# A change to a kernel

A Trainium2 kernel in raw Bass. Each change is traced through the code before it is run; then its result is given, and at the end why.

## The inputs

From the reference program:

~~~python
kernel_name = 'mk_seq_postln_d1_jaxref_r4_386a6e'
_drawn_inputs = setup_inputs
def setup_inputs(seed: int=0):
    np.random.seed(seed)
    _w = jnp.asarray
    def _L0_attn_setup():
        import jax, jax.numpy as jnp
        import numpy as np
        B, N, D = (2, 1024, 512)
        H, DH, W = (8, 128, 128)
        SCALE = 8.0
        def _l2norm(t):
            return t / jnp.maximum(jnp.linalg.norm(t, axis=-1, keepdims=True), 1e-12)
        key = jax.random.key(seed)
        ks = jax.random.split(key, 5)
        return {'x': jax.random.normal(ks[0], (B, N, D), jnp.float32), 'Wq': jax.random.normal(ks[1], (H * DH, D), jnp.float32) * 0.02, 'Wkv': jax.random.normal(ks[2], (2 * H * DH, D), jnp.float32) * 0.02, 'q_scale': jnp.ones((DH,), jnp.float32), 'k_scale': jnp.ones((DH,), jnp.float32), 'Wg': jax.random.normal(ks[3], (H, D), jnp.float32) * 0.02, 'bg': jnp.zeros((H,), jnp.float32), 'Wo': jax.random.normal(ks[4], (D, H * DH), jnp.float32) * 0.02}
    _L0_attn_in = _L0_attn_setup()
    def _L0_ffn_setup():
        import jax, jax.numpy as jnp
        import numpy as np
        B, S, DIM = (2, 512, 512)
        INTER = 256
        E = 8
        K = 2
        N_SHARED = 1
        ROUTE_SCALE = 1.0
        key = jax.random.key(seed)
        ks = jax.random.split(key, 8)
        s_in = 1.0 / np.sqrt(DIM)
        s_hid = 1.0 / np.sqrt(INTER)
        return {'x': jax.random.normal(ks[0], (B, S, DIM), dtype=jnp.float32), 'gate_w': jax.random.normal(ks[1], (E, DIM), dtype=jnp.float32) * s_in, 'w1': jax.random.normal(ks[2], (E, INTER, DIM), dtype=jnp.float32) * s_in, 'w2': jax.random.normal(ks[3], (E, DIM, INTER), dtype=jnp.float32) * s_hid, 'w3': jax.random.normal(ks[4], (E, INTER, DIM), dtype=jnp.float32) * s_in, 'ws1': jax.random.normal(ks[5], (N_SHARED * INTER, DIM), dtype=jnp.float32) * s_in, 'ws2': jax.random.normal(ks[6], (DIM, N_SHARED * INTER), dtype=jnp.float32) * s_hid, 'ws3': jax.random.normal(ks[7], (N_SHARED * INTER, DIM), dtype=jnp.float32) * s_in}
    _L0_ffn_in = _L0_ffn_setup()
    _d = {'L0_attn_x': _L0_attn_in['x'], 'L0_attn_Wq': _L0_attn_in['Wq'], 'L0_attn_Wkv': _L0_attn_in['Wkv'], 'L0_attn_q_scale': _L0_attn_in['q_scale'], 'L0_attn_k_scale': _L0_attn_in['k_scale'], 'L0_attn_Wg': _L0_attn_in['Wg'], 'L0_attn_bg': _L0_attn_in['bg'], 'L0_attn_Wo': _L0_attn_in['Wo'], 'L0_ffn_gate_w': _L0_ffn_in['gate_w'], 'L0_ffn_w1': _L0_ffn_in['w1'], 'L0_ffn_w2': _L0_ffn_in['w2'], 'L0_ffn_w3': _L0_ffn_in['w3'], 'L0_ffn_ws1': _L0_ffn_in['ws1'], 'L0_ffn_ws2': _L0_ffn_in['ws2'], 'L0_ffn_ws3': _L0_ffn_in['ws3']}
    _x0 = _d['L0_attn_x']
    _d['L0_attn_x'] = jax.random.normal(jax.random.fold_in(jax.random.key(seed), 1), (4, 1024, 512), dtype=_x0.dtype)
    del _x0
    return _d
def setup_inputs(seed=0):
    import zlib
    import numpy as np
    out = dict(_drawn_inputs(seed))
    spreads = {'L0_attn_q_scale': (1.0, 0.6), 'L0_attn_k_scale': (1.0, 0.6), 'L0_attn_bg': (0.0, 0.8)}
    factors = {'L0_attn_Wq': 2.705, 'L0_attn_Wg': 5.837}
    for name, (base, spread) in spreads.items():
        noise = np.random.default_rng([zlib.crc32(name.encode()), seed]).standard_normal(out[name].shape)
        drawn = base * np.exp(spread * noise) if base else spread * noise
        out[name] = jnp.asarray(drawn.astype(out[name].dtype))
    for name, factor in factors.items():
        out[name] = (out[name] * factor).astype(out[name].dtype)
    return out
~~~

## The kernel

This version passes the check below. Parts that the changes do not touch are left out, as marked.

~~~python
from contextlib import ExitStack
import concourse.bass as bass
from concourse import mybir
ALU = mybir.AluOpType
ACT = mybir.ActivationFunctionType
F32 = mybir.dt.float32
F32R = mybir.dt.float32r
U32 = mybir.dt.uint32
I32 = mybir.dt.int32
AX_X = mybir.AxisListType.X
P = 128
D = 512
DC = D // P
H = 8
T = 4096
NT = T // P
# ... lines 17 to 19 left out
I = 256
# ... lines 21 to 23 left out
GRP = 512
HPG = GRP // P
NX = (2 * T + E * (P - 1)) // P
NX += NX % 2
S1 = 22
POOL_SPLITS = 2
NQ = NX + NT
NSC = 2 * NT
def block_kernel(nc, x, xT, wqkvT, woT, wgT, bg, qs, ks, gateT, w13T, w2T, out):
    x2_d = nc.dram_tensor("x2_d", [T, D], F32, kind="Internal").ap()
    slot_d = nc.dram_tensor("slot_d", [NX * P, 2], F32, kind="Internal").ap()
    eo_d = nc.dram_tensor("eo_d", [2 * T + NX * P, D], F32, kind="Internal").ap()
    z_d = nc.dram_tensor("z_d", [T, D], F32, kind="Internal").ap()
    with ExitStack() as ctx:
        def sem(name):
            return ctx.enter_context(nc.semaphore(name))
        def sbuf(stack, name, shape, dt=F32):
            return stack.enter_context(nc.sbuf_tensor(name, shape, dt))
        bank = [ctx.enter_context(nc.psum_tensor(f"bank{i}", [P, GRP], F32)) for i in range(8)]
        psA, psS, psT, psO, psY = bank[0:2], bank[2:4], bank[4:6], bank[6], bank[7]
# ... lines 44 to 47 left out
        bn6 = sbuf(ctx, "bn6", [P, 6])
# ... lines 49 to 57 left out
        sa = ExitStack()
        wh = sbuf(sa, "wh", [P, DC, 3 * H * P], F32R)
        wl = sbuf(sa, "wl", [P, DC, 3 * H * P], F32R)
        sw = ExitStack()
        passing = sbuf(sw, "passing", [P, 4, DC, GRP])
        sw.close()
        woh = sbuf(sa, "woh", [P, H, D], F32R)
        wol = sbuf(sa, "wol", [P, H, D], F32R)
# ... lines 66 to 76 left out
        xr = sbuf(sa, "xr", [P, 2, D])
# ... lines 78 to 102 left out
        sa.close()
        sb = ExitStack()
        s3 = ExitStack()
        ga = sbuf(s3, "ga", [P, 2, 2, D])
        gb = sbuf(s3, "gb", [P, 2, 2, D])
        zl = sbuf(s3, "zl", [P, 2, 2, D])
        oo = sbuf(s3, "oo", [P, 2, D])
        ve2 = sbuf(s3, "ve2", [P, 2])
        mv2 = sbuf(s3, "mv2", [P, 2, 2, 2])
        rs2 = sbuf(s3, "rs2", [P, 2, 2])
        nm2 = sbuf(s3, "nm2", [P, 2, 2])
        s3.close()
        s1 = ExitStack()
        wide_t = [sbuf(s1, f"r{n}", [P, NT, E]) for n in range(7)]
        r_m = sbuf(s1, "r_m", [P, NT])
        rev = sbuf(s1, "rev", [P, NT, E])
        tri = sbuf(s1, "tri", [P, P])
        ones = sbuf(s1, "ones", [P, P])
        carry = sbuf(s1, "carry", [P, E, NT])
        tot = sbuf(s1, "tot", [P, E, NT])
        inc = sbuf(s1, "inc", [P, E, NT])
        small = sbuf(s1, "small", [P, 6, E])
        small_i = sbuf(s1, "small_i", [P, 2, E], I32)
        jx = sbuf(s1, "jx", [P, NX, E])
        used = 4 * (11 * NT * E + NT + 2 * P + 8 * E + NX * E)
        sbuf(s1, "to_the_last_two_experts", [P, ((E - 2) * IC * GRP * 4 - used) // 4])
        fs = sbuf(s1, "fs", [P, DC, GRP])
        s1.close()
        w2e = sbuf(sb, "w2e", [P, E, IC, GRP])
        sh13h = sbuf(sb, "sh13h", [P, DC, GRP], F32R)
        sh13l = sbuf(sb, "sh13l", [P, DC, GRP], F32R)
        sh2 = sbuf(sb, "sh2", [P, IC, GRP])
        bx = sbuf(sb, "bx", [P, 2, D])
        bh = sbuf(sb, "bh", [P, 2, DC, P], F32R)
        bl = sbuf(sb, "bl", [P, 2, DC, P], F32R)
        gg = sbuf(sb, "gg", [P, 2, I])
        gT = sbuf(sb, "gT", [P, 2, IC, P])
        eo = sbuf(sb, "eo", [P, 2, D])
# ... lines 141 to 146 stand in the diff
        wg_in = sem("wg_in")
        small_in = sem("small_in")
        consts = sem("consts")
        kv_clear = sem("kv_clear")
        ident0 = sem("ident0")
        w_in = [sem(f"w_in{i}") for i in range(6)]
        w_hi = sem("w_hi")
        w_lo = sem("w_lo")
        wg_split = sem("wg_split")
        qks_s = sem("qks_s")
        xt_in = [sem(f"xt_in{i}") for i in range(2)]
        xr_in = [sem(f"xr_in{i}") for i in range(2)]
        x_hi = sem("x_hi")
        x_lo = sem("x_lo")
        proj = sem("proj")
        sq_s = sem("sq_s")
        ss_s = sem("ss_s")
        ssmax_s = sem("ssmax_s")
        rn_s = sem("rn_s")
        scaled = sem("scaled")
        z_half = sem("z_half")
        z_read = sem("z_read")
        ez_s = sem("ez_s")
        v_s = sem("v_s")
        tr_s = sem("tr_s")
        trev = sem("trev")
        sim_s = sem("sim_s")
        mask_s = sem("mask_s")
        masked = sem("masked")
        nmx_s = sem("nmx_s")
# ... lines 177 to 191 left out
        x2_s = sem("x2_s")
        x2t_s = sem("x2t_s")
        x2_hi = sem("x2_hi")
        x2_lo = sem("x2_lo")
        lg_s = sem("lg_s")
        lg_read = sem("lg_read")
        x2_out = [sem(f"x2_out{i}") for i in range(2)]
        rt = sem("rt")
        rt_exp = sem("rt_exp")
        tok0 = sem("tok0")
        tok_zero = sem("tok_zero")
        b_const = sem("b_const")
        counts = sem("counts")
        slots_s = sem("slots_s")
        scat = sem("scat")
        tok_in = sem("tok_in")
        tok_turned = sem("tok_turned")
        idx_s = sem("idx_s")
        fs_in = sem("fs_in")
        f_hi = sem("f_hi")
        f_lo = sem("f_lo")
        sh2_in = sem("sh2_in")
        w2_in = sem("w2_in")
        bx_in = [sem(f"bx_in{i}") for i in range(2)]
        bxg_in = [sem(f"bxg_in{i}") for i in range(2)]
        idxc_s = sem("idxc_s")
        dstc_s = sem("dstc_s")
        tx_s = sem("tx_s")
        bx_hi = sem("bx_hi")
# ... lines 221 to 226 stand in the diff
        tg_s = sem("tg_s")
        gt_s = sem("gt_s")
        eo_s = sem("eo_s")
        res_s2 = sem("res_s2")
        wres_s = sem("wres_s")
        eo_out = [sem(f"eo_out{i}") for i in range(2)]
        exo_out = [sem(f"exo_out{i}") for i in range(2)]
        g_in = [sem(f"g_in{i}") for i in range(2)]
        z_in = [sem(f"z_in{i}") for i in range(2)]
        y_s = sem("y_s")
        fbn = sem("fbn")
        fmv = sem("fmv")
        fve = sem("fve")
        frs = sem("frs")
        fnm = sem("fnm")
        o_s = sem("o_s")
        o_out = [sem(f"o_out{i}") for i in range(2)]
        turns = {e.engine: sem(f"turns{n}") for n, e in enumerate((nc.sync, nc.gpsimd, nc.vector, nc.tensor))}
        block = ctx.enter_context(nc.Block())
        PROJ = ["q0", "z", "k0", "q1", "k1", "v0", "v1"]
        QKV_COLS = {"q0": 0, "k0": H * P, "q1": GRP, "k1": H * P + GRP, "v0": 2 * H * P, "v1": 2 * H * P + GRP}
        PROJ_QK = ["q0", "k0", "q1", "k1"]
        W_LOADS = ["q0", "k0", "q1", "k1", "v0", "v1"]
        def projected(s, name):
            return 7 * s + PROJ.index(name) + 1
        NW = 8
        def in_steps(eng, step):
            for s in range(4):
                step(s, s % 2)
# ... lines 256 to 261 left out
        def settled(eng):
            eng.sem_inc(turns[eng.engine], 1)
        def stages(s, middle):
            return (middle or s < NT), (middle or 1 <= s <= NT), (middle or 2 <= s <= NT + 1), (middle or s >= 3)
        def kind(q):
            return None if q < 0 or q >= NQ else "ex" if S1 <= q < S1 + NX else "sh"
        def row(q, q0):
            return q - S1 if kind(q0) == "ex" else q if q0 < S1 else q - NX
        def shape_of(q):
            return ([kind(q + k) for k in range(-4, 4)], min(q, 8), q < 2 * E, q < 2 * E - 2,
                    max(-12, q - S1) if q < S1 else 0, max(0, min(q - S1 - NX, 5)))
        def taken(q, q0):
            return (res_s2 if kind(q0) == "sh" else wres_s), row(q, q0) + 1
        def stored(q, q0):
            n = row(q, q0) - q0 % 2 if kind(q0) == "sh" else row(q, q0) - q0 % 2
            return (eo_out if kind(q0) == "sh" else exo_out)[q0 % 2], 8 * n + 16
        def tile_steps(eng, step):
            q = 0
            while q < NQ:
                n = 1
                while q + 2 * n < NQ and all(shape_of(q + k) == shape_of(q + 2 * n + k) for k in range(2)):
                    n += 1
                if n > 1:
                    with eng.Fori(q // 2, q // 2 + n) as i:
                        step(2 * i, q, i)
                        step(2 * i + 1, q + 1, i)
                else:
                    step(q, q, q // 2)
                    step(q + 1, q + 1, q // 2)
                q += 2 * n
            step(NQ, NQ, NQ // 2)
        PAIRS = NT // 2
        FIRST = S1 + NX
# ... lines 295 to 300 stand in the diff
            eng.wait_ge(lg_read, NT)
            for q in x2_out:
                eng.wait_ge(q, 16 * NT // 2)
        @block.sync
        def _(sp):
            sp.dma_start(xt[:, 0, :, :], xT[:, 0:P].rearrange("(c p) n -> p c n", p=P)).then_inc(xt_in[0], 16)
            for n in range(NW):
                if n >= 6:
                    sp.wait_ge(w_lo, n - 5)
                if n < 6:
                    c0 = [0, H * P, GRP, H * P + GRP, 2 * H * P, 2 * H * P + GRP][n]
                    src = wqkvT[:, c0:c0 + GRP].rearrange("(c p) n -> p c n", p=P)
                else:
                    src = woT[(n - 6) * HPG * P:(n - 5) * HPG * P, :].rearrange("(c p) n -> p c n", p=P)
                sp.dma_start(stage[n % 6], src).then_inc(w_in[n % 6], 16)
            def weights(e, n, part):
                if part == 0 and not (isinstance(n, int) and n == 0):
                    sp.wait_ge(f_lo, n)
                    settled(sp)
                c = slice(part * DC // 2, (part + 1) * DC // 2)
                src = w13T[bass.ds(e, 1), :, :].rearrange("a (c p) n -> p (a c) n", p=P)
                sp.dma_start(fs[:, c, :], src[:, c, :]).then_inc(fs_in, 16)
            def load(q, q0):
                sp.dma_start(bx[:, q0 % 2, :], x2_d[bass.ds(row(q, q0) * P, P), :]).then_inc(bx_in[q0 % 2], 16)
            def load_residual(q, q0):
                if q0 >= 2:
                    sp.wait_ge(*stored(q - 2, q0 - 2))
                    settled(sp)
                sp.dma_start(eo[:, q0 % 2, :], x2_d[bass.ds(row(q, q0) * P, P), :]).then_inc(res_in[q0 % 2], 16)
            def step(s, par, middle=False):
# ... lines 331 to 342 left out
                if middle or s + 1 < NT:
                    if middle or s >= 1:
                        sp.wait_ge(x_lo, s)
                        settled(sp)
                    sp.dma_start(xt[:, 1 - par, :, :],
                                 xT[:, bass.ds((s + 1) * P, P)].rearrange("(c p) n -> p c n", p=P))\
                      .then_inc(xt_in[1 - par], 16)
                if out_on:
                    w = s - 2
                    sp.wait_ge(x2_s, w + 1)
                    settled(sp)
                    sp.dma_start(x2_d[bass.ds(w * P, P), :], xr[:, par, :]).then_inc(x2_out[par], 16)
                if proj_on:
                    if middle or s >= 2:
                        sp.wait_ge(x2_out[par], 16 * (s // 2) if not middle else 8 * (s - par))
                        settled(sp)
                        sp.wait_ge(x2t_s, s - 1)
                        settled(sp)
                    sp.dma_start(xr[:, par, :], x[bass.ds(s * P, P), :]).then_inc(xr_in[par], 16)
            in_steps(sp, step)
            phase_a_over(sp)
            for part in range(2):
                weights(0, 1, part)
            def combine(c, c0):
                b = c0 % 2
                if c0 < PAIRS:
                    if c0 >= 2:
                        sp.wait_ge(y_s, 2 * c - 2)
                        settled(sp)
                    for dst, src in ((ga, eo_d), (gb, eo_d[T:2 * T, :])):
                        sp.dma_start(dst[:, b, :, :],
                                     src[bass.ds(c * 2 * P, 2 * P), :].rearrange("(t p) n -> p t n", p=P))\
                          .then_inc(g_in[b], 16)
                if c0 >= 2:
                    for k in range(2):
# ... lines 378 to 384 stand in the diff
            def step(q, q0, half):
                par = q0 % 2
                if kind(q0 + 2) == "sh":
                    sp.wait_ge(tx_s, q + 1)
                    settled(sp)
# ... lines 390 to 397 stand in the diff
                    e = q0 - (S1 - 9)
                    if e == 0:
                        sp.wait_ge(slots_s, 1)
                    if e == E - 2:
                        sp.wait_ge(f_lo, E + 1)
                    sp.dma_start(w2e[:, e, :, :], w2T[e, :, :].rearrange("(c p) n -> p c n", p=P)).then_inc(w2_in, 16)
                if q0 == FIRST + 1:
                    for i in range(2):
                        sp.wait_ge(exo_out[i], 16 * NX // 2)
                    sp.wait_ge(eo_s, FIRST)
# ... lines 408 to 414 stand in the diff
                      .then_inc(eo_out[1 - par], 16)
                if q0 == S1 - 4:
                    sp.wait_ge(scat, 16 * NSC)
# ... lines 418 to 424 stand in the diff
                sp.wait_ge(q, 16 * NT // 2)
        @block.gpsimd
        def _(pool):
            def split_x(s, par, first=False):
                pool.wait_ge(xt_in[par], 8 * (s - par) + 16)
                if not first:
                    pool.wait_ge(proj, 7 * (s - 1))
                settled(pool)
                pool.tensor_copy(xh[:, par, :, :], xt[:, par, :, :]).then_inc(x_hi, 1)
                pool.wait_ge(x_hi, s + 1)
                pool.tensor_tensor(xl[:, par, :, :], xt[:, par, :, :], xh[:, par, :, :].bitcast(F32), ALU.subtract)\
                    .then_inc(x_lo, 1)
            split_x(0, 0, first=True)
            pool.memset(ident[:, :], 0.0).then_inc(ident0, 1)
            pool.memset(nhalf[:, :], -0.5).then_inc(consts, 1)
            pool.memset(mask[:, :, :, :], 0.0).then_inc(ident0, 1)
            pool.memset(prevm[:, :], 0.0).then_inc(ident0, 1)
            pool.memset(flag[:, :], 0.0).then_inc(ident0, 1)
            pool.iota(rec[:, :, :, 0], pattern=[[P, NT], [T, 2]], base=0, channel_multiplier=1,
                      allow_small_or_imprecise_dtypes=True).then_inc(consts, 1)
            empty = slot_f[:, :, :].rearrange("p a j -> p (a j)").rearrange("p (j a) -> p j a", a=2)
            pool.iota(empty[:, :, 0], pattern=[[1, NX]], base=2 * T, channel_multiplier=NX,
                      allow_small_or_imprecise_dtypes=True).then_inc(tok0, 1)
            pool.memset(empty[:, :, 1], 0.0).then_inc(tok0, 1)
            pool.wait_ge(tok0, 2)
            pool.dma_start(slot_d.rearrange("(p j) a -> p j a", p=P), empty).then_inc(tok_zero, 16)
            pool.wait_ge(ident0, 4)
            pool.affine_select(out=ident[:, :], in_=ident[:, :], compare_op=ALU.not_equal, fill=1.0, base=0,
                               pattern=[[-1, P]], channel_multiplier=1).then_inc(consts, 1)
            for slot in range(2):
# ... lines 455 to 482 left out
            def normalise(u, g):
                pool.wait_ge(gs_s, 2 * u + g + 1)
                pool.wait_ge(exp_s, 2 * u + g + 1)
                pool.tensor_tensor(pp[:, g * HPG:(g + 1) * HPG, :], pp[:, g * HPG:(g + 1) * HPG, :],
                                   gs[:, g * HPG:(g + 1) * HPG].unsqueeze(2).to_broadcast([P, HPG, 2 * P]),
# ... lines 488 to 511 left out
            in_steps(pool, step)
            phase_a_over(pool)
            def scatter_records():
                pool.wait_ge(tok_zero, 16)
                pool.wait_ge(slots_s, 1)
                for i in range(NT):
                    for k in range(2):
                        pool.indirect_dma_start(out=slot_d,
                                                out_offset=bass.IndirectOffsetOnAxis(slot_u[:, k, i:i + 1], 0),
                                                in_=rec[:, i, k, :], in_offset=None).then_inc(scat, 16)
            def gather(q, q0):
                par = q0 % 2
                pool.wait_ge(tx_s, q - 1)
                settled(pool)
                pool.tensor_copy(idxc[:, par, :], idx_u[:, bass.ds(row(q, q0), 1)]).then_inc(idxc_s, 1)
                pool.wait_ge(idxc_s, row(q, q0) + 1)
                settled(pool)
                pool.indirect_dma_start(out=bx[:, par, :], out_offset=None, in_=x2_d,
                                        in_offset=bass.IndirectOffsetOnAxis(idxc[:, par, :], 0)).then_inc(bxg_in[par], 16)
            def scatter_results(q, q0):
                par = q0 % 2
                if q0 >= S1 + 2:
                    pool.wait_ge(*stored(q - 2, q0 - 2))
                    settled(pool)
                pool.tensor_copy(dstc[:, par, :], dst_u[:, bass.ds(row(q, q0), 1)]).then_inc(dstc_s, 1)
                pool.wait_ge(*taken(q, q0))
                settled(pool)
                pool.wait_ge(dstc_s, row(q, q0) + 1)
                settled(pool)
                pool.indirect_dma_start(out=eo_d, out_offset=bass.IndirectOffsetOnAxis(dstc[:, par, :], 0),
# ... lines 542 to 547 stand in the diff
                if q0 % 2 and q0 < 2 * POOL_SPLITS:
                    e = bass.ds(half, 1)
                    pool.wait_ge(f_hi, half + 2)
                    settled(pool)
                    pool.tensor_tensor(w13l[:, e, :, :].rearrange("p a c n -> p (a c) n"), fs[:, :, :],
                                       w13h[:, e, :, :].rearrange("p a c n -> p (a c) n").bitcast(F32),
                                       ALU.subtract).then_inc(f_lo, 1)
                if q0 == 2 * POOL_SPLITS:
                    scatter_records()
                if kind(q0 + 3) == "ex":
                    if q0 + 3 == S1:
                        pool.wait_ge(idx_s, 1)
                    gather(q + 3, q0 + 3)
                if q0 >= 1 and kind(q0 - 1) == "ex":
                    scatter_results(q - 1, q0 - 1)
                if combining(q0):
                    combine(q - FIRST - 1, q0 - FIRST - 1)
            tile_steps(pool, step)
            for c in LATER:
                combine(c, c)
        @block.scalar
        def _(act):
            act.dma_start(wgs[:, 0, :, :], wgT.rearrange("(c p) n -> p c n", p=P)).then_inc(wg_in, 16)
            act.dma_start(wgs[:, 1, :, :], gateT.rearrange("(c p) n -> p c n", p=P)).then_inc(wg_in, 16)
            act.dma_start(bgb[:, :], bg.partition_broadcast(P)).then_inc(small_in, 16)
            act.dma_start(qks[:, :], qs.rearrange("(p a) -> p a", a=1)).then_inc(small_in, 16)
            act.dma_start(ksc[:, :], ks.rearrange("(p a) -> p a", a=1)).then_inc(small_in, 16)
            def weight_high(n):
                act.wait_ge(w_in[n % 6], 16 * (n // 6 + 1))
                if n < 6:
                    c0 = QKV_COLS[W_LOADS[n]]
                    dst = wh[:, :, c0:c0 + GRP]
# ... lines 580 to 590 left out
            def split_b(q, q0):
                par = q0 % 2
                act.wait_ge(tx_s, q + 1)
                if q0 >= 2:
                    act.wait_ge(h_s, q - 1)
                act.activation(bh[:, par, :, :], bank[par][:, :], ACT.Copy).then_inc(bx_hi, 1)
# ... lines 597 to 611 left out
            def exps(u, g):
                act.wait_ge(nmx_s, 2 * u + g + 1)
                for h in range(g * HPG, (g + 1) * HPG):
                    ins = act.activation(pp[:, h, :], pp[:, h, :], ACT.Exp, bias=nmx[:, h:h + 1],
# ... lines 616 to 660 left out
                if attn_on:
                    p_T(u, 0, u_first)
                    o_high(u, 0, u_first)
                if proj_on and not first:
                    v_copy(s, 0, par, attn_on)
                if attn_on:
                    p_T(u, 1, False)
                    o_high(u, 1, u_first)
                if not middle and s == NT:
                    split_w(sh13h[:, :, :], 0)
                    split_b(0, 0)
                if out_on:
                    act.wait_ge(x2t_s, w + 1)
                    if middle or w >= 1:
                        act.wait_ge(lg_s, w)
                    act.activation(x2h[:, :, :], psT[0][:, :], ACT.Copy).then_inc(x2_hi, 1)
                if proj_on:
                    v_copy(s, 1, par, attn_on)
                    act.wait_ge(z_read, s + 1)
                    if attn_on:
                        act.wait_ge(gden_s, 2 * s)
                    act.activation(ez[:, :], zb[:, :], ACT.Exp, scale=-1.0).then_inc(ez_s, 1)
            in_steps(act, step)
            phase_a_over(act)
            act.wait_ge(rt, 3)
            act.activation(wide_t[1][:, :, :], wide_t[0][:, :, :], ACT.Exp).then_inc(rt_exp, 1)
            def combine(c, c0):
                if 2 <= c0 <= PAIRS + 1:
                    b = c0 % 2
                    act.wait_ge(fnm, c - 1)
# ... lines 691 to 697 stand in the diff
                if q0 + 1 < NQ:
                    split_b(q + 1, q0 + 1)
                if q0 >= 1:
                    act.wait_ge(tg_s, q)
                    if q0 >= 3:
                        act.wait_ge(eo_s, q - 2)
                    act.activation(gT[:, 1 - par, :, :], bank[4 + 1 - par][:, 0:I], ACT.Copy).then_inc(gt_s, 1)
                if q0 < NQ:
                    act.wait_ge(h_s, q + 1)
                    if q0 >= 2:
                        act.wait_ge(tg_s, q - 1)
                    act.activation(gg[:, par, :], bank[2 + par][:, 0:I], ACT.Silu).then_inc(sil_s, 1)
                if q0 >= 1 and kind(q0 - 1) == "ex":
                    act.wait_ge(eo_s, q)
                    act.wait_ge(*stored(q - 3, q0 - 3))
                    act.activation(eo[:, 1 - par, :], bank[6 + 1 - par][:, :], ACT.Copy,
                                   scale=slot_w[:, bass.ds(row(q - 1, q0 - 1), 1)]).then_inc(wres_s, 1)
                if par and q0 < 2 * E:
                    split_w(w13h[:, bass.ds(half, 1), :, :].rearrange("p a c n -> p (a c) n"), half + 1)
                if combining(q0):
                    combine(q - FIRST - 1, q0 - FIRST - 1)
            tile_steps(act, step)
            for c in LATER:
                combine(c, c)
        @block.tensor
        def _(pe):
            def turn_tokens(q, q0):
                par = q0 % 2
                landed = bxg_in if kind(q0) == "ex" else bx_in
                pe.wait_ge(landed[par], 8 * (row(q, q0) - par) + 16)
                if q0 >= 2:
                    pe.wait_ge(bx_lo, q - 1)
                for c in range(DC):
                    mm = pe.transpose(bank[par][:, c * P:(c + 1) * P], bx[:, par, c * P:(c + 1) * P], ident[:, :])
                mm.then_inc(tx_s, 1)
            def expert_at(j):
                settled(pe)
                return nc.values_load(expert_of[0:1, bass.ds(j, 1)], engines=[mybir.EngineType.PE], min_val=0,
                                      max_val=E - 1, skip_runtime_bounds_check_because="it is a count cut off at E - 1")
            def hidden(q, q0):
# ... lines 738 to 743 left out
                if q0 == S1:
                    pe.wait_ge(f_lo, U)
                if kind(q0) == "ex":
                    e = expert_at(row(q, q0))
                    hi, lo = (w[:, bass.ds(e, 1), :, :].rearrange("p a c n -> p (a c) n") for w in (w13h, w13l))
                else:
                    hi, lo = sh13h[:, :, :], sh13l[:, :, :]
                for c in range(DC):
                    for k, (a, b) in enumerate(((bh, hi), (bh, lo), (bl, hi))):
                        mm = pe.matmul(bank[2 + par][:, :], a[:, par, c, :], b[:, c, :], start=(c == 0 and k == 0),
                                       stop=(c == DC - 1 and k == 2))
                mm.then_inc(h_s, 1)
            def turn_g(q, q0):
# ... lines 757 to 760 left out
                for m in range(IC):
                    mm = pe.transpose(bank[4 + par][:, m * P:(m + 1) * P], gg[:, par, m * P:(m + 1) * P], ident[:, :])
                mm.then_inc(tg_s, 1)
            def expert_out(q, q0):
# ... lines 765 to 772 left out
                if q0 == S1:
                    pe.wait_ge(w2_in, 16 * E)
                if kind(q0) == "ex":
                    w2 = w2e[:, bass.ds(expert_at(row(q, q0)), 1), :, :].rearrange("p a c n -> p (a c) n")
                else:
                    w2 = sh2[:, :, :]
                for m in range(IC):
                    mm = pe.matmul(bank[6 + par][:, :], gT[:, par, m, :], w2[:, m, :], start=(m == 0), stop=(m == IC - 1))
                mm.then_inc(eo_s, 1)
            def count_choices():
                pe.wait_ge(b_const, 7)
                pe.wait_ge(rt, M_STEP)
                for n, sums in enumerate((tri, ones)):
                    pe.matmul(bank[7][:, n * NT * E:(n + 1) * NT * E], sums[:, :],
# ... lines 787 to 948 left out
            def step(q, q0, half):
                if q0 == S1 - 3:
                    pe.wait_ge(tok_in, 16)
                    pe.wait_ge(gt_s, S1 - 4)
                    for n in range(2):
                        pe.transpose(bank[SLOT_BANK][:, I + n * NX:I + (n + 1) * NX], slot_t[:, :, n], ident[0:NX, 0:NX])\
                          .then_inc(tok_turned, 1)
                if q0 + 1 < NQ:
# ... lines 957 to 959 left out
                if 1 <= q0 < NQ:
# ... lines 961 to 967 left out
        def _(dve):
            dve.memset(vv[:, 1, :, :], 0.0).then_inc(kv_clear, 1)
            def weight_low(n):
                dve.wait_ge(w_hi, n + 1)
                if n < 6:
                    c0 = QKV_COLS[W_LOADS[n]]
                    hi, lo = wh[:, :, c0:c0 + GRP], wl[:, :, c0:c0 + GRP]
# ... lines 975 to 988 left out
            def split_b(q, q0):
                par = q0 % 2
                dve.wait_ge(bx_hi, q + 1)
                dve.tensor_tensor(bl[:, par, :, :].rearrange("p c n -> p (c n)"), bank[par][:, :],
                                  bh[:, par, :, :].rearrange("p c n -> p (c n)").bitcast(F32), ALU.subtract)\
                   .then_inc(bx_lo, 1)
            def sums(s, j, first=False):
# ... lines 996 to 999 left out
                dve.tensor_reduce(ssum[:, :], sq[:, :].rearrange("p (h d) -> p h d", d=P), AX_X, ALU.add)\
# ... lines 1001 to 1005 left out
            def scale(s, j, attn_on):
# ... lines 1007 to 1010 left out
                dve.tensor_tensor(qkn[:, j, :].rearrange("p (h d) -> p h d", d=P),
                                  psA[j % 2][:, :].rearrange("p (h d) -> p h d", d=P),
                                  rnorm[:, :].unsqueeze(2).to_broadcast([P, HPG, P]), ALU.mult).then_inc(scaled, 1)
            def mask_max(u, g, upar, first):
                for b in range(2):
# ... lines 1016 to 1019 left out
                    settled(dve)
                    for hh in range(2):
                        h = g * HPG + 2 * b + hh
                        dve.tensor_tensor_reduce(
                            pp[:, h, :], psS[b][:, hh * 2 * P:(hh + 1) * 2 * P],
                            mask[:, upar, :, :].rearrange("p k j -> p (k j)"), 1.0, -3e38, ALU.add, ALU.max,
# ... lines 1026 to 1029 left out
            def gate_scale(u, g, first):
# ... lines 1031 to 1034 left out
                dve.scalar_tensor_tensor(out=gden[:, c], in0=ez[:, c], scalar=1.0, in1=esum[:, c],
                                         op0=ALU.add, op1=ALU.mult).then_inc(gden_s, 1)
# ... lines 1037 to 1045 left out
            def add_gate(s, first=False):
# ... lines 1047 to 1049 left out
                dve.tensor_tensor(zt8[:, :], psA[1][:, 0:H], bgb[:, :], ALU.add).then_inc(z_half, 1)
                dve.wait_ge(z_half, s + 1)
                dve.tensor_tensor(zb[:, :], psA[1][:, H:2 * H], zt8[:, :], ALU.add).then_inc(z_read, 1)
# ... lines 1053 to 1065 left out
            def layernorm_stats(src, n, bn, m, v, prev):
                dve.bn_stats(bn6[:, :], src).then_inc(bn, 1)
                dve.wait_ge(bn, n + 1)
                settled(dve)
                dve.bn_aggr(mv[:, :], bn6[:, :]).then_inc(m, 1)
# ... lines 1071 to 1073 left out
                dve.tensor_scalar(vareps[:, :], mv[:, 1:2], EPS, None, ALU.add).then_inc(v, 1)
            def step(s, par, middle=False):
# ... lines 1076 to 1086 left out
                if route_on:
                    dve.wait_ge(lg_s, s - 2)
                    dve.tensor_copy(logits[:, bass.ds(s - 3, 1), :], psA[1][:, 2 * E:4 * E].unsqueeze(1))\
# ... lines 1090 to 1095 left out
                if out_on:
                    dve.wait_ge(wo_s, w + 1)
                    dve.wait_ge(xr_in[par], 8 * (w - par) + 16)
                    dve.tensor_tensor(xr[:, par, :], psY[:, :], xr[:, par, :], ALU.add).then_inc(res_s, 1)
# ... lines 1100 to 1140 left out
            def per_tile(ap):
                return ap.unsqueeze(2).to_broadcast(wide)
            chained(dve.tensor_tensor(shifted, logits[:, :, 0:E], logits[:, :, E:2 * E], ALU.add))
# ... lines 1144 to 1146 left out
            chained(dve.tensor_reduce(r_m[:, :], scores_e, AX_X, ALU.add))
# ... lines 1148 to 1150 left out
            for k, chosen in enumerate((first_e, second_e)):
# ... lines 1152 to 1156 left out
                if k == 0:
                    chained(dve.scalar_tensor_tensor(out=left, in0=chosen, scalar=-2.0, in1=scores_e,
                                                     op0=ALU.mult, op1=ALU.add))
            chained(dve.tensor_tensor(both_e, first_e, second_e, ALU.add))
            assert route_step[0] == M_STEP
            for k, chosen in enumerate((first_e, second_e)):
                chained(dve.tensor_tensor(work, scores_e, chosen, ALU.mult))
                chained(dve.tensor_reduce(rec[:, :, k, 1], work, AX_X, ALU.add))
# ... lines 1165 to 1167 left out
            def count_runs():
                dve.wait_ge(counts, 2)
                chained(dve.tensor_copy(before, bank[7][:, 0:NT * E].rearrange("p (t e) -> p t e", e=E)))
                chained(dve.tensor_copy(tot[:, :, :], bank[7][:, NT * E:2 * NT * E].rearrange("p (t e) -> p e t", e=E)))
                dve.sem_inc(cnt_read, 1)
                chained(dve.tensor_tensor_scan(flat(inc), flat(carry), flat(tot), 0.0, ALU.mult, ALU.add))
                chained(dve.tensor_tensor(tot[:, :, :], inc[:, :, :], tot[:, :, :], ALU.subtract))
            def place_runs():
                chained(dve.tensor_scalar(small_i[:, 0, :], inc[:, :, NT - 1], float(P - 1), None, ALU.add))
                chained(dve.tensor_scalar(small_i[:, 1, :], small_i[:, 0, :], 7, None, ALU.arith_shift_right))
                chained(dve.tensor_copy(small[:, 0, :], small_i[:, 1, :]))
                chained(dve.tensor_tensor_scan(small[:, 1, :], ones[:, 0:E], small[:, 0, :], 0.0, ALU.mult, ALU.add))
                chained(dve.tensor_tensor(small[:, 2, :], small[:, 1, :], small[:, 0, :], ALU.subtract))
                chained(dve.tensor_scalar(small[:, 3, :], small[:, 2, :], float(P), None, ALU.mult))
            def place_tokens():
                chained(dve.tensor_tensor(work, before, tot[:, :, :].rearrange("p e t -> p t e"), ALU.add))
                chained(dve.tensor_tensor(work, work, small[:, 3, :].unsqueeze(1).to_broadcast(wide), ALU.add))
                for k, chosen in enumerate((first_e, second_e)):
                    chained(dve.tensor_tensor(left, work, chosen, ALU.mult))
                    chained(dve.tensor_reduce(r_m[:, :], left, AX_X, ALU.add))
                    chained(dve.tensor_copy(slot_u[:, k, :], r_m[:, :]))
            def place_experts():
                chained(dve.tensor_tensor(jx[:, :, :], jx[:, :, :], small[:, 1, :].unsqueeze(1).to_broadcast([P, NX, E]),
                                          ALU.is_ge))
                dve.wait_ge(tok_zero, 16)
                chained(dve.tensor_reduce(slot_f[:, 0, :], jx[:, :, :], AX_X, ALU.add))
                chained(dve.tensor_scalar(expert_of[:, :], slot_f[:, 0, :], float(E - 1), None, ALU.min))
                dve.sem_inc(slots_s, 1)
            def slot_contents():
                dve.wait_ge(tok_turned, 2)
                chained(dve.tensor_copy(slot_f[:, 0, :], bank[SLOT_BANK][:, I:I + NX]))
                chained(dve.tensor_copy(slot_w[:, :], bank[SLOT_BANK][:, I + NX:I + 2 * NX]))
                chained(dve.tensor_copy(dst_u[:, :], slot_f[:, 0, :]))
                chained(dve.tensor_scalar(slot_f[:, 1, :], slot_f[:, 0, :], float(T), float(T), ALU.is_ge, ALU.mult))
                chained(dve.tensor_tensor(slot_f[:, 0, :], slot_f[:, 0, :], slot_f[:, 1, :], ALU.subtract))
                chained(dve.tensor_scalar(idx_u[:, :], slot_f[:, 0, :], float(T - 1), None, ALU.min))
                dve.sem_inc(idx_s, 1)
            def total(c, c0):
                b = c0 % 2
# ... lines 1207 to 1220 stand in the diff
                dve.wait_ge(fmv, 2 * c + 2)
                if c0 > 0:
                    dve.wait_ge(frs, c)
                dve.tensor_scalar(ve2[:, :], mv2[:, b, :, 1], EPS, None, ALU.add).then_inc(fve, 1)
            def mean_share(c, c0):
                b = c0 % 2
                dve.wait_ge(frs, c + 1)
                if c0 >= 2:
                    dve.wait_ge(o_s, 2 * c - 2)
                dve.scalar_tensor_tensor(out=nm2[:, b, :], in0=mv2[:, b, :, 0], scalar=-1.0, in1=rs2[:, b, :],
                                         op0=ALU.mult, op1=ALU.mult).then_inc(fnm, 1)
            def combine(c, c0):
                if 2 <= c0 <= PAIRS + 1:
                    mean_share(c - 2, c0 - 2)
                if 1 <= c0 <= PAIRS:
                    total(c - 1, c0 - 1)
            def step(q, q0, half):
                par = q0 % 2
                if q0 == S1 - 3:
                    slot_contents()
                if q0 + 1 < NQ:
                    split_b(q + 1, q0 + 1)
                if q0 < NQ:
                    dve.wait_ge(sil_s, q + 1)
                    dve.tensor_tensor(gg[:, par, :], bank[2 + par][:, I:2 * I], gg[:, par, :], ALU.mult)\
                       .then_inc(g_s, 1)
                if q0 == 1:
                    count_runs()
                if q0 == 2:
                    place_runs()
                if q0 == 3:
                    place_tokens()
                if q0 == 4:
# ... lines 1254 to 1262 stand in the diff
                            w13h[:, e, :, :].rearrange("p a c n -> p (a c) n"), half + 1)
                if combining(q0):
                    combine(q - FIRST - 1, q0 - FIRST - 1)
            tile_steps(dve, step)
            for c in LATER:
                combine(c, c)
def in_steps_dve(dve, step, mask, prevm, flag, masked, mask_s):
    def set_mask(s, i, first=False):
        if not first:
            dve.wait_ge(masked, 8 * (s - 1))
        dve.tensor_scalar(mask[:, 0, 1, :], prevm[:, :], flag[:, bass.ds(i, 1)], None, ALU.add).then_inc(mask_s, 1)
        dve.wait_ge(mask_s, i + 1)
    for s in range(4):
        if s % 2:
            set_mask(s, s // 2, first=(s == 1))
        step(s, s % 2)
    with dve.Fori(2, NT // 2) as i:
        step(2 * i, 0, middle=True)
        set_mask(2 * i + 1, i)
        step(2 * i + 1, 1, middle=True)
    step(NT, 0)
    step(NT + 1, 1)
    step(NT + 2, 0)
_INS = ["x", "xT", "wqkvT", "woT", "wgT", "bg", "qs", "ks", "gateT", "w13T", "w2T"]
def kernel(**inputs):
    import numpy as _np
    import concourse.bacc as _bacc
    from concourse import mybir as _mybir
    from concourse.bass_utils import run_bass_kernel_spmd as _run
    a = {k: _np.asarray(v) for k, v in inputs.items()}
    x = a["L0_attn_x"].reshape(T, D)
# ... lines 1294 to 1311 left out
    for name in _INS:
        arr = _np.ascontiguousarray(laid[name])
        arrays[f"in_{name}"] = arr
        args.append(nc.dram_tensor(f"in_{name}", arr.shape, _mybir.dt.from_np(arr.dtype), kind="ExternalInput").ap())
    out = nc.dram_tensor("out_0", (T, D), F32, kind="ExternalOutput").ap()
# ... lines 1317 to 1319 left out
~~~

## The check

Each version is built for the chip and then run in the instruction-level simulator with its race detector on. The run must end, and the outputs must be finite and agree with the reference within bounds. A version can fail by a data race, a semaphore race, a deadlock, NaN or inf, wrong values, a read of memory that it has not written, or a refusal by the build. The simulator fills memory that was never written with NaN and refuses most reads of bytes that still belong to an earlier tile.

## Change 1, to the kernel above

~~~diff
--- before.py
+++ after.py
@@ -141,6 +141,9 @@
         idxc = sbuf(sb, "idxc", [P, 2, 1], U32)
         dstc = sbuf(sb, "dstc", [P, 2, 1], U32)
         slot_t = sbuf(sb, "slot_t", [NX, P, 2])
+        s4 = ExitStack()
+        zs = sbuf(s4, "zs", [P, NT - S1, D])
+        s4.close()
         w13h = sbuf(sb, "w13h", [P, E, DC, GRP], F32R)
         w13l = sbuf(sb, "w13l", [P, E, DC, GRP], F32R)
         sb.close()
@@ -221,6 +224,7 @@
         bx_lo = sem("bx_lo")
         h_s = sem("h_s")
         res_in = [sem(f"res_in{i}") for i in range(2)]
+        zs_in = [sem(f"zs_in{i}") for i in range(2)]
         cnt_read = sem("cnt_read")
         sil_s = sem("sil_s")
         g_s = sem("g_s")
@@ -295,6 +299,9 @@
         LATER = range(NQ - FIRST - 1, PAIRS + 2)
         SLOT_BANK = 4 + (S1 - 3) % 2
         M_STEP = 19
+        ZS_PARTS = ((0, 4), (4, NT - S1))
+        def z_of(c, c0):
+            return zl[:, c0 % 2, :, :] if c0 < S1 // 2 else zs[:, 2 * c0 - S1:2 * c0 - S1 + 2, :]
         def combining(q0):
             return FIRST + 1 <= q0 < NQ
         def phase_a_over(eng):
@@ -378,7 +385,7 @@
                         sp.wait_ge(o_s, 2 * (c - 2) + k + 1)
                         settled(sp)
                         sp.dma_start(out[bass.ds((2 * (c - 2) + k) * P, P), :], oo[:, k, :]).then_inc(o_out[k], 16)
-                if c0 < PAIRS:
+                if c0 < S1 // 2:
                     sp.dma_start(zl[:, b, :, :],
                                  z_d[bass.ds(c * 2 * P, 2 * P), :].rearrange("(t p) n -> p t n", p=P))\
                       .then_inc(z_in[b], 16)
@@ -390,8 +397,14 @@
                     load(q + 2, q0 + 2)
                 if par and 2 <= q0 < 2 * E:
                     weights(half, half + 1, 1)
-                if 2 <= q0 < NQ and kind(q0) == "sh":
+                if 2 <= q0 < S1:
                     load_residual(q, q0)
+                if q0 in (FIRST, FIRST + 1):
+                    if q0 == FIRST:
+                        sp.wait_ge(h_s, FIRST)
+                    a, b = ZS_PARTS[q0 - FIRST]
+                    sp.dma_start(zs[:, a:b, :], x2_d[(S1 + a) * P:(S1 + b) * P, :].rearrange("(t p) n -> p t n", p=P))\
+                      .then_inc(zs_in[q0 - FIRST], 16)
                 if not par and 2 <= q0 < 2 * E:
                     weights(half, half + 1, 0)
                 if S1 - 9 <= q0 < S1 - 1:
@@ -408,7 +421,7 @@
                 if combining(q0):
                     assert 2 * (q0 - FIRST) <= S1
                     combine(q - FIRST - 1, q0 - FIRST - 1)
-                if q0 >= 1 and kind(q0 - 1) == "sh":
+                if 1 <= q0 <= S1:
                     sp.wait_ge(*taken(q - 1, q0 - 1))
                     settled(sp)
                     sp.dma_start(z_d[bass.ds(row(q - 1, q0 - 1) * P, P), :], eo[:, 1 - par, :])\
@@ -418,7 +431,7 @@
                     sp.dma_start(slot_t[:, :, :], slot_d.rearrange("(j p) a -> j p a", p=P)).then_inc(tok_in, 16)
             tile_steps(sp, step)
             for q in eo_out:
-                sp.wait_ge(q, 16 * NT // 2)
+                sp.wait_ge(q, 16 * S1 // 2)
             for c in LATER:
                 combine(c, c)
             for q in o_out:
@@ -542,6 +555,9 @@
                                         in_=eo[:, par, :], in_offset=None).then_inc(exo_out[par], 16)
             def combine(c, c0):
                 if 1 <= c0 <= PAIRS:
+                    if c0 >= 3:
+                        pool.wait_ge(o_s, 2 * c - 4)
+                        settled(pool)
                     pool.wait_ge(fve, c)
                     pool.tensor_tensor(rs2[:, 1 - c0 % 2, :], ve2[:, :], nhalf[:, 0:2], ALU.pow).then_inc(frs, 1)
             def step(q, q0, half):
@@ -691,7 +707,7 @@
                     for k in range(2):
                         if c0 >= 3:
                             act.wait_ge(o_out[k], 16 * (c - 2))
-                        act.activation(oo[:, k, :], zl[:, b, k, :], ACT.Identity, bias=nm2[:, b, k:k + 1],
+                        act.activation(oo[:, k, :], z_of(c - 2, c0 - 2)[:, k, :], ACT.Identity, bias=nm2[:, b, k:k + 1],
                                        scale=rs2[:, b, k:k + 1]).then_inc(o_s, 1)
             def step(q, q0, half):
                 par = q0 % 2
@@ -1207,14 +1223,18 @@
                 dve.wait_ge(g_in[b], 16 * (c - b) + 32)
                 dve.tensor_tensor(ga[:, b, :, :], ga[:, b, :, :], gb[:, b, :, :], ALU.add).then_inc(y_s, 1)
                 dve.wait_ge(y_s, 2 * c + 1)
-                dve.wait_ge(z_in[b], 8 * (c - b) + 16)
-                dve.tensor_tensor(zl[:, b, :, :], zl[:, b, :, :], ga[:, b, :, :], ALU.add).then_inc(y_s, 1)
+                z = z_of(c, c0)
+                if c0 < S1 // 2:
+                    dve.wait_ge(z_in[b], 8 * (c - b) + 16)
+                else:
+                    dve.wait_ge(res_s2, 2 * c + 2)
+                dve.tensor_tensor(z, z, ga[:, b, :, :], ALU.add).then_inc(y_s, 1)
                 dve.wait_ge(y_s, 2 * c + 2)
                 for k in range(2):
                     n = 2 * c + k
                     if c0 > 0 or k > 0:
                         dve.wait_ge(fmv, n)
-                    dve.bn_stats(bn6[:, :], zl[:, b, k, :]).then_inc(fbn, 1)
+                    dve.bn_stats(bn6[:, :], z[:, k, :]).then_inc(fbn, 1)
                     dve.wait_ge(fbn, n + 1)
                     settled(dve)
                     dve.bn_aggr(mv2[:, b, k, :], bn6[:, :]).then_inc(fmv, 1)
@@ -1254,9 +1274,16 @@
                     place_experts()
                 if q0 >= 1 and kind(q0 - 1) == "sh":
                     dve.wait_ge(eo_s, q)
-                    dve.wait_ge(res_in[1 - par], 8 * (row(q - 1, q0 - 1) - (1 - par)) + 16)
-                    dve.tensor_tensor(eo[:, 1 - par, :], bank[6 + 1 - par][:, :], eo[:, 1 - par, :], ALU.add)\
-                       .then_inc(res_s2, 1)
+                    if q0 <= S1:
+                        dve.wait_ge(res_in[1 - par], 8 * (row(q - 1, q0 - 1) - (1 - par)) + 16)
+                        on = eo[:, 1 - par:2 - par, :]
+                    else:
+                        if q0 == FIRST + 1:
+                            dve.wait_ge(zs_in[0], 16)
+                        if q0 == FIRST + 1 + ZS_PARTS[1][0]:
+                            dve.wait_ge(zs_in[1], 16)
+                        on = zs[:, bass.ds(q - 1 - FIRST, 1), :]
+                    dve.tensor_tensor(on, bank[6 + 1 - par][:, :].unsqueeze(1), on, ALU.add).then_inc(res_s2, 1)
                 if par and 2 * POOL_SPLITS < q0 < 2 * E:
                     e = bass.ds(half, 1)
                     split_w(w13l[:, e, :, :].rearrange("p a c n -> p (a c) n"),
~~~

### Trace

1. Hunks in order.
 - SBUF: `zs` [P, 10, 512] F32 (20 KiB per partition) is opened and closed just before `w13h`, so it lies on the first 20 KiB of `w13h`.
 - Semaphores: `zs_in[0..1]`.
 - Helpers: `ZS_PARTS` = ((0,4),(4,10)); `z_of` picks `zl` for c0 < 11, else a pair of `zs`.
 - SP combine: the z_d load runs only for c0 < 11.
 - SP step: `load_residual` only for 2 <= q0 < 22; two DMAs x2_d → `zs` at q0 = 94 and 95.
 - SP step: the z_d store only for 1 <= q0 <= 22. SP tail: `eo_out` target becomes 16*S1//2.
 - Pool combine: a new wait on `o_s` before `rs2` is written.
 - ACT combine: input is `z_of(...)[:, k, :]`.
 - DVE total: in place on z, with `z_in` or `res_s2` waited.
 - DVE step: the result goes to `eo` for q0 <= 22, else to `zs`.

2. Constants. NX = (8192 + 8*127)//128 = 71, made even: 72. FIRST = 94, NQ = 104, PAIRS = 16, LATER = 9..17. Tiles 0..21 are shared rows 0..21, tiles 22..93 are expert tiles, tiles 94..103 are shared rows 22..31. Combine c0 = 0..8 runs in steps 95..103.

3. Are the new exact tests on q0 safe inside `Fori`? `shape_of` ends in max(0, min(q-94, 5)). Pair 94 has (0,1), 96 has (2,3), 98 has (4,5), 100 has (5,5); pair 102 differs from 100 because kind(104) is None. Pair 92 differs from 94 in its kinds. So 94 to 103 are all unrolled with plain integers, and q0 == 94, 95 and 99 each occur once. At the other edge, tiles 10 to 21 carry distinct q-S1 values from -11 on, and 22 has its own kinds, so `q0 < S1` and `q0 <= S1` never split a loop body. Closed.

4. Does `zs` overwrite live weights? `zs` covers `w13h` experts 0, 1 and half of 2. The last readers are the PE's `hidden` of expert tiles, the last of them tile 93. Each `hidden` ends in `mm.then_inc(h_s, 1)`, so tile 93 brings `h_s` to 94. SP runs `sp.wait_ge(h_s, FIRST)` before the first DMA, and the second follows in SP's own program. The Trainium skill says matmuls complete in program order, so the last increment covers the earlier ones. The DVE and Pool subtractions that read `w13h` come before `f_lo`, which the PE waits for at q0 = S1. Shared tiles from 94 on read `sh13h`. Closed by the `h_s` wait.

5. Source and landing of `zs`. x2_d rows 22*128 to 26*128 go to slots 0:4, and 26*128 to 32*128 to slots 4:10; shapes [128,4,512] and [128,6,512] match. x2_d is complete by the `x2_out` waits in `phase_a_over`. DVE at q0 = 95 waits `zs_in[0]` >= 16 and uses slot 95-1-94 = 0. At q0 = 99 it waits `zs_in[1]` and uses slot 4, the first of part two. At q0 = 104 it uses slot 9. Each semaphore carries one DMA, so 16 means all of it landed. Slots 0..3 are disjoint from what the second DMA writes. Every byte is written before it is read.

6. Operand shapes of the DVE add: `on` is [P,1,512], the PSUM operand is `bank[...][:, :].unsqueeze(1)`, also [P,1,512]. One input is from PSUM and one from SBUF, all F32, so the rule against two PSUM tensor inputs is kept.

7. Can SP's wait for `h_s` stop the pipeline? `hidden(93)` needs tokens gathered by Pool at q0 = 90 and the splits on ACT and DVE. Tiles 94 and 95 are loaded by SP in steps 92 and 93. Nothing leading to `hidden(93)` waits for SP's step 94. DVE step 95 needs the DMA of SP step 94, and DVE step 99 that of SP step 95, which is issued ahead of the `exo_out` waits. No cycle.

8. `eo` without the late residual loads. Rows 0..21 use it as before: load at q0, add at q0+1, store by SP at steps 1..22. The loads of rows 0 and 1 are in lines left out; the removed condition began at q0 = 2 as well. ACT for expert tile 22 (step 23) waits `stored(20)` and at step 24 `stored(21)`; both stores are still issued. The largest row stored is 21.

9. Counts. `eo_out[par]` receives 11 stores of 16 = 176 = 16*22//2. `z_in[b]` at c = 10: 8*10+16 = 96, six loads of 16 (c = 0,2,...,10). `res_s2` still rises once for each shared tile, in row order, so bank 6/7 waits through `taken` keep their values. DVE's wait `res_s2 >= 2*c+2` at c = 11 is 24: rows 22 and 23, the slots 0 and 1 that `z_of` returns. At c = 15 it is 32, slots 8 and 9.

10. Is z_d complete before it is read? Combines 0..8 read rows 0..17, whose stores SP waited for in `load_residual` up to q0 = 21 (stored(19)). Combines 9 and 10 read rows 18..21 after the 176 waits. Rows 22 on are neither written nor read. Closed.

11. What did the dropped z loads order for c >= 11? SP waited `o_s` for pair c-2 before loading z, and DVE waited `z_in`; this kept `rs2`, `nm2` and `mv2` from being rewritten early.
 - `rs2`: Pool at combine c writes the slot of pair c-1, last read for pair c-3. The new `o_s >= 2*c-4` covers ACT through pair c-3, and ACT had waited `fnm`, so DVE's read is covered too. For c = 12: 20, that is pairs 0..9; correct.
 - `nm2`: `mean_share(c)` keeps `o_s >= 2*c-2`.
 - `ve2`: rewritten after `frs >= c`, unchanged.

12. `mv2[:, b]` is rewritten by `bn_aggr` in `total(c)`, last read by `mean_share(c-2)`. Is that ordered with no `z_in`? Both run on DVE. `mean_share(c-2)` is issued in combine c, ahead of `total(c-1)`, whose `y_s` and `fmv` increments DVE itself waits for. The Trainium skill states that the VectorE queue is strict FIFO and that a next op held by the pipe flush does not overtake, so completion of the later instruction puts the read behind. Closed.

13. The zs values through the tail. `total(c)` adds `ga` into z, waits `y_s >= 2*c+2`, then `bn_stats` reads `z[:, k, :]`. ACT reads the same slots after `fnm`, which follows through `frs` and `fve`. No later write hits these slots. `zl` is last loaded at c = 10, after `o_s` of pair 8.

14. Does Pool's new wait make a cycle? Pool combine c needs ACT's output of pair c-3, produced in ACT combine c-1, which needs `mean_share(c-3)` and so Pool's combine c-2. All are earlier. `settled(pool)` has an entry in `turns`. Its trips start at c0 = 3 with `o_s >= 2`.

15. Weighing. The riskiest new access is the DMA into `zs` on top of `w13h`, closed by `sp.wait_ge(h_s, FIRST)`. Next is the `rs2` reuse, closed by Pool's new `o_s` wait. The remaining doubt is the same-engine reuse of `mv2` and the lines left out. The forecast is that the version passes.

Verdict before the run: it passes the check (chance of passing: 87 in 100).

### Result

The version passed the check.

## Why change 1 passed

A near version failed with a data race:

~~~text
RaceCondition: Single-core race (core 0)
WRITE(rs2) without proper synchronization with prior op READ(rs2) which is Activation instruction #1259, but this WRITE is only synchronized with Activation instructions through #1258.
Prior Instruction I-2335 : ACT Activation wait:S[o_out0]>=144 out=[dt.float32@oo_set:[[1024, 128], [1, 512]]] in=[dt.float32@zl_set+1024:[[2048, 128], [1, 512]], dt.float32@nm2_set+2:[[4, 128], [1, 1]], dt.float32@rs2_set+2:[[4, 128], [1, 1]], 0] func=ActivationFunctionType.Identity  update:S[o_s]++1
[cut]
~~~

From that version to this one:

~~~diff
--- before.py
+++ after.py
@@ -556,4 +556,7 @@
             def combine(c, c0):
                 if 1 <= c0 <= PAIRS:
+                    if c0 >= 3:
+                        pool.wait_ge(o_s, 2 * c - 4)
+                        settled(pool)
                     pool.wait_ge(fve, c)
                     pool.tensor_tensor(rs2[:, 1 - c0 % 2, :], ve2[:, :], nhalf[:, 0:2], ALU.pow).then_inc(frs, 1)
~~~

The easy place to break was `rs2`, which has two slots. Pool's `combine` at c writes the slot of pair c-1, last read by ACT for pair c-3. In the kernel before the change SP loaded z for each pair from pair 2 on after `sp.wait_ge(o_s, 2 * (c - 2) + k + 1)`. DVE's `z_in` wait passed that order on, through `fve`, to Pool.

The change ends z loads at pair 10, since `if c0 < S1 // 2` means c0 < 11. For pair 11 DVE waits `res_s2` in place of `z_in`; its `g_in` loads are issued ahead of SP's `o_s` wait in the same `combine`. Without Pool's new wait, DVE's last bound before `fve` 12 is 18, from pair 10's load and `mean_share(10)`: pairs 0 to 8.

The near version's message fits. The ACT read waits `o_out0` >= 144 = 16 * 9, so it is pair 9, k = 0, slot 1 (`rs2_set+2`), the 19th `o_s` increment. The write was ordered only through #1258, likely the 18th. The writer is likely Pool's `pow` for pair 11; the message names only `rs2`.

`pool.wait_ge(o_s, 2 * c - 4)` is 20 at c = 12 and covers both reads of pair 9. The rule comes from the message: a write needs an order after the earlier read on another engine. The `zs` bytes over `w13h` are held by `sp.wait_ge(h_s, FIRST)`.

On a chip. No chip run of this version is shown, and a pass in the simulator leaves that open.

The trace in hindsight. The forecast was right. Step 11 decided it: it asked what the dropped z loads had ordered and got 20 for c = 12, pairs 0..9, exactly the pair in the near version's message.

Step 3 has one false value: "tiles 10 to 21 carry distinct q-S1 values from -11 on". Tile 10 gives 10 - 22 = -12; -11 starts at tile 11. The boundary at 22 still holds.

Step 4 leaned on `f_lo, U` with U not printed. Step 9 leaned on left-out waits for banks 6 and 7, and step 8 on left-out loads of rows 0 and 1. The pass settles these in the simulator, and also the `mv2` reuse of step 12.

To carry over. When a DMA load is dropped from part of a pipeline, list what its wait and its semaphore ordered for other double-buffered tiles, and recompute the bound for the first trip without it.
